# A change to a kernel

A Trainium2 kernel in raw Bass. Each change is traced through the code before it is run; then its result is given, and at the end why.

## The inputs

From the reference program:

~~~python
kernel_name = 'mk_dlrm_tower_d1_rec_r8_5a60a1'
~~~

The reference program's inputs, by name, type and shape:

~~~text
r_dense_proj: float32 [512, 128]
ids: int32 [512, 26]
tbl_0: float32 [1250, 128]
tbl_1: float32 [12500, 128]
tbl_2: float32 [1000, 128]
tbl_3: float32 [1000, 128]
tbl_4: float32 [1250, 128]
tbl_5: float32 [1250, 128]
tbl_6: float32 [1000, 128]
tbl_7: float32 [1000, 128]
tbl_8: float32 [1000, 128]
tbl_9: float32 [12500, 128]
tbl_10: float32 [125000, 128]
tbl_11: float32 [12500, 128]
tbl_12: float32 [1250, 128]
tbl_13: float32 [12500, 128]
tbl_14: float32 [12500, 128]
tbl_15: float32 [12500, 128]
tbl_16: float32 [1250, 128]
tbl_17: float32 [12500, 128]
tbl_18: float32 [12500, 128]
tbl_19: float32 [1000, 128]
tbl_20: float32 [1250, 128]
tbl_21: float32 [1000, 128]
tbl_22: float32 [1250, 128]
tbl_23: float32 [1000, 128]
tbl_24: float32 [1250, 128]
tbl_25: float32 [1000, 128]
W_top1: float32 [607, 512]
b_top1: float32 [512]
W_top2: float32 [512, 256]
b_top2: float32 [256]
W_top3: float32 [256, 1]
~~~

## The kernel

This version passes the check below.

~~~python
from contextlib import ExitStack
import concourse.bass as bass
from concourse import mybir
F32 = mybir.dt.float32
F32R = mybir.dt.float32r
I32 = mybir.dt.int32
ALU = mybir.AluOpType
ACT = mybir.ActivationFunctionType
P = 128
TILES = 4
D = 128
FEATURES = 26
VECS = FEATURES + 1
NPAIRS = VECS * (VECS - 1) // 2
S = 4
QUAD = P // S
GROUPS = P // S
UNIT = 8
UNITS = GROUPS // UNIT
GBANKS = 2
HID1, HID2 = 512, 256
HP = 125
ROUNDS = [[2], [3], [6, 7], [8, 19], [21, 23], [0, 4], [5, 12], [25]]
NK = [8, 8, 8, 8, 8, 10, 10, 8]
NR = len(ROUNDS)
WIDE = 2
ONEHOT = [f for fs in ROUNDS for f in fs]
FIRST_OF = [sum(len(fs) for fs in ROUNDS[:r]) for r in range(NR)]
NH = len(ONEHOT)
MAXK = max(NK)
GATHERED = [f for f in range(FEATURES) if f not in ONEHOT]
BATCHES = [GATHERED[0:4], GATHERED[4:7], GATHERED[7:10], GATHERED[10:13]]
NB = len(BATCHES)
MAXB = max(len(b) for b in BATCHES)
PIECE = 2
PIECES = [(r, i) for r in range(NR) for i in range(NK[r] // PIECE)]
TSLOTS = 3
PSLOTS = 3
HOTS = PIECE * PSLOTS
GSLOTS = 6
AFTER_HOT = {(0, 1, 0): 7, (0, 1, 2): 11, (0, 2, 1): 15}
AFTER_GRAM = {(3, 1, 0): 1, (3, 1, 1): 2, (3, 1, 2): 3, (3, 2, 0): 4, (3, 2, 1): 5, (3, 2, 2): 6, (3, 3, 0): 7,
              (3, 3, 1): 8}
FBANKS = 4
WARM_UPS = 18
SLOT_OF = [0] + [f + 1 for f in GATHERED] + [f + 1 for f in ONEHOT]
FIRST_GATHERED = 1
FIRST_HOT = 1 + len(GATHERED)
HALF = VECS // 2
PAIR_COLS = HALF + 1
THIRDS = 3
THIRD = VECS // THIRDS
KROWS = THIRD * PAIR_COLS
def order_of_work():
    def gram(t, *units):
        return [("gram", t, u) for u in units]
    def batch(t, i):
        return [("batch", t, i)]
    def hot(r):
        return [("hot", r)]
    out = hot(0) + hot(1) + hot(2) + [("dense",)] + batch(0, 0) + hot(3) + batch(0, 1) + batch(0, 2)
    out += hot(4) + batch(0, 3) + hot(5) + batch(1, 0) + batch(1, 1) + hot(6) + batch(1, 2) + batch(1, 3)
    out += hot(7) + batch(2, 0) + gram(0, 0, 1, 2, 3) + batch(2, 1)
    out += gram(1, 0) + batch(2, 2) + [("turn", 0)] + gram(1, 1) + [("l1", 0)] + gram(1, 2) + [("h1t", 0)]
    out += batch(2, 3) + gram(1, 3) + [("l2", 0)] + gram(2, 0) + [("turn", 1)] + batch(3, 0) + gram(2, 1)
    out += [("l1", 1)] + gram(2, 2) + [("h1t", 1)] + batch(3, 1) + gram(2, 3) + [("l2", 1)] + batch(3, 2)
    out += [("turn", 2)] + batch(3, 3) + gram(3, 0) + [("l1", 2)] + gram(3, 1) + [("h1t", 2)] + gram(3, 2)
    out += [("l2", 2)] + gram(3, 3) + [("turn", 3), ("l1", 3), ("h1t", 3), ("l2", 3)]
    return out
STEPS = order_of_work()
FILLS = []
for step in STEPS:
    if step[0] == "hot":
        FILLS += [("fill", FIRST_OF[step[1]] + k) for k in range(len(ROUNDS[step[1]]))]
    elif step[0] in ("dense", "batch"):
        FILLS.append(step)
FILL_OF = {s: i for i, s in enumerate(FILLS)}
assert sorted(FILLS) == sorted([("dense",)] + [("fill", o) for o in range(NH)]
                               + [("batch", t, i) for t in range(TILES) for i in range(NB)])
LAST_FILL = [max(i for i, s in enumerate(FILLS) if s[0] != "batch" or s[1] == t) for t in range(TILES)]
BY_DVE = [s[0] == "batch" and i > FILL_OF["fill", NH - 1] for i, s in enumerate(FILLS)]
L2_BANK = FBANKS - 1
BANK_OF = [i % FBANKS if i <= FILL_OF["fill", NH - 1] else (i - FILL_OF["fill", NH - 1]) % (FBANKS - 1)
           for i in range(len(FILLS))]
FORMER = [max([j for j in range(i) if BANK_OF[j] == BANK_OF[i]], default=None) for i in range(len(FILLS))]
LAST_IN_L2 = max(i for i in range(len(FILLS)) if BANK_OF[i] == L2_BANK)
LANDS = [16 * sum(len(BATCHES[m % NB]) for m in range(n % GSLOTS, n + 1, GSLOTS)) for n in range(TILES * NB)]
def piece(r, i):
    return PIECES.index((r, i))
BC_LANDS = [16 * (r // TSLOTS + 1) for r in range(NR)]
TABLE_LANDS = [32 * sum(len(ROUNDS[m]) for m in range(r % TSLOTS, r + 1, TSLOTS)) for r in range(NR)]
def build(nc, ins, out):
    tables = [ins[f"tbl_{f}"] for f in range(FEATURES)]
    W1, W2 = ins["W_top1"], ins["W_top2"]
    assert all(tables[f].shape[0] == HP * NK[r] for r in range(NR) for f in ROUNDS[r])
    with ExitStack() as ctx:
        def sb(name, shape, dt):
            return ctx.enter_context(nc.sbuf_tensor(name, shape, dt))
        def sem(name):
            return ctx.enter_context(nc.semaphore(name))
        vec = sb("vec", [P, TILES, P, QUAD], F32)
        gathered = sb("gathered", [P, GSLOTS, MAXB, D], F32)
        dense = sb("dense", [P, TILES, D], F32)
        dense_t = sb("dense_t", [P, TILES, P], F32)
        ids_sb = sb("ids_sb", [P, TILES, FEATURES], I32)
        ident = sb("ident", [P, P], F32)
        row_id8_i = sb("row_id8_i", [P, 8], I32)
        row_id8 = sb("row_id8", [P, 8], F32)
        row_id10_i = sb("row_id10_i", [P, 10], I32)
        row_id10 = sb("row_id10", [P, 10], F32)
        tab_raw = sb("tab_raw", [P, TSLOTS, WIDE, MAXK * D], F32)
        ids_bc = sb("ids_bc", [P, TSLOTS, WIDE, TILES * P], I32)
        tab_hi = sb("tab_hi", [P, PSLOTS, WIDE, PIECE * D], F32R)
        tab_lo = sb("tab_lo", [P, PSLOTS, WIDE, PIECE * D], F32R)
        hot = sb("hot", [P, HOTS, WIDE, TILES * P], F32R)
        w1_raw = sb("w1_raw", [P, THIRDS, HID1], F32)
        w1_hi = sb("w1_hi", [P, THIRDS, HID1], F32R)
        w1_lo = sb("w1_lo", [P, THIRDS, HID1], F32R)
        w1_dense = sb("w1_dense", [P, HID1], F32)
        w1_second = sb("w1_second", [P, HID1], F32)
        w2_sb = sb("w2_sb", [P, 4, HID2], F32)
        b2_sb = sb("b2_sb", [1, HID2], F32)
        ones = sb("ones", [1, P], F32)
        ones_r = sb("ones_r", [1, P], F32R)
        b2_hi = sb("b2_hi", [1, HID2], F32R)
        b2_lo = sb("b2_lo", [1, HID2], F32R)
        w3_bc = sb("w3_bc", [P, HID2], F32)
        second = sb("second", [P, PAIR_COLS], I32)
        pairs = sb("pairs", [P, 2, PAIR_COLS, GROUPS], F32)
        by_sample = sb("by_sample", [P, 2, QUAD, PAIR_COLS], F32)
        turned_hi = sb("turned_hi", [P, 2, THIRDS, P], F32R)
        turned_lo = sb("turned_lo", [P, 2, THIRDS, P], F32R)
        h1 = sb("h1", [P, HID1], F32)
        h1t = sb("h1t", [P, 4, P], F32)
        y = sb("y", [P, TILES], F32)
        fill_ps = ctx.enter_context(nc.psum_tensor("fill_ps", [P, FBANKS, 512], F32))
        gram_ps = ctx.enter_context(nc.psum_tensor("gram_ps", [P, GBANKS, 512], F32))
        l1_ps = ctx.enter_context(nc.psum_tensor("l1_ps", [P, HID1], F32))
        turn_ps = ctx.enter_context(nc.psum_tensor("turn_ps", [P, 4, P], F32))
        l2_out = fill_ps[:, L2_BANK, 0:HID2]
        ids_landed = sem("ids_landed")
        dense_landed = sem("dense_landed")
        w1_landed = [sem(f"w1_landed{k}") for k in range(THIRDS)]
        dense_w1_landed = sem("dense_w1_landed")
        w2_landed = sem("w2_landed")
        w3_landed = sem("w3_landed")
        b2_landed = sem("b2_landed")
        second_landed = sem("second_landed")
        first_half_landed = sem("first_half_landed")
        table_landed = [sem(f"table_landed{i}") for i in range(TSLOTS)]
        bc_landed = [sem(f"bc_landed{i}") for i in range(TSLOTS)]
        batch_landed = [sem(f"batch_landed{i}") for i in range(GSLOTS)]
        ident_zeroed = sem("ident_zeroed")
        ident_made = sem("ident_made")
        row_ids_made = sem("row_ids_made")
        row_ids_cast = sem("row_ids_cast")
        pads_zeroed = sem("pads_zeroed")
        pairs_zeroed = sem("pairs_zeroed")
        bias_rows_set = sem("bias_rows_set")
        ones_set = sem("ones_set")
        tab_hi_made = sem("tab_hi_made")
        tab_lo_made = sem("tab_lo_made")
        hot_made = sem("hot_made")
        piece_used = sem("piece_used")
        fill_made = sem("fill_made")
        dense_turned = sem("dense_turned")
        fill_copied_act = sem("fill_copied_act")
        fill_copied_dve = sem("fill_copied_dve")
        gram_made = sem("gram_made")
        first_taken = sem("first_taken")
        second_taken = sem("second_taken")
        by_sample_made = sem("by_sample_made")
        turned = sem("turned")
        turned_hi_made = sem("turned_hi_made")
        turned_lo_made = sem("turned_lo_made")
        w1_summed = sem("w1_summed")
        w1_hi_made = sem("w1_hi_made")
        w1_lo_made = sem("w1_lo_made")
        b2_split = sem("b2_split")
        l1_made = sem("l1_made")
        h1_made = sem("h1_made")
        h1t_made = sem("h1t_made")
        h1t_copied = sem("h1t_copied")
        l2_made = sem("l2_made")
        y_made = sem("y_made")
        out_written = sem("out_written")
        def fill_copy(copy, step, bank):
            src = fill_ps[:, bank, :]
            if step[0] == "fill":
                return copy(vec[:, :, :, FIRST_HOT + step[1]].rearrange("p t (g s) -> p t g s", s=S),
                            src.rearrange("p (s g t) -> p t g s", t=TILES, s=S))
            if step[0] == "dense":
                return copy(vec[:, :, :, 0].rearrange("p t (g s) -> p t g s", s=S),
                            src.rearrange("p (t s g) -> p t g s", t=TILES, s=S))
            n = len(BATCHES[step[2]])
            first = FIRST_GATHERED + sum(len(b) for b in BATCHES[:step[2]])
            return copy(vec[:, step[1], :, first:first + n].rearrange("p (g s) n -> p g s n", s=S),
                        src[:, 0:n * P].rearrange("p (n s g) -> p g s n", n=n, s=S))
        def wait_copied(eng, i):
            n = sum(BY_DVE[:i + 1])
            eng.wait_ge(fill_copied_act, i + 1 - n)
            if n:
                eng.wait_ge(fill_copied_dve, n)
        def wait_piece_used(eng, c):
            r, i = PIECES[c]
            if i == NK[r] // PIECE - 1:
                eng.wait_ge(fill_made, FILL_OF["fill", FIRST_OF[r] + len(ROUNDS[r]) - 1] + 1)
            else:
                eng.wait_ge(piece_used, c + 1 - r)
        def gram_block(i, columns):
            return gram_ps[:, i % GBANKS, 0:UNIT * VECS].rearrange("p (g a) -> p a g", g=UNIT)[:, columns, :]
        def pair_block(t, u, columns):
            return pairs[:, t % 2, columns, UNIT * u:UNIT * (u + 1)]
        block = ctx.enter_context(nc.Block())
        @block.sync
        def _(sp):
            def load_tables(r):
                slot = r % TSLOTS
                if r >= TSLOTS:
                    sp.wait_ge(hot_made, PIECE * (piece(r - TSLOTS, 0) + NK[r - TSLOTS] // PIECE))
                n = len(ROUNDS[r])
                own_ids = ins["ids_hot"][FIRST_OF[r]:FIRST_OF[r] + n, :].rearrange("(o n) q -> o (n q)", o=1)
                sp.dma_start(ids_bc[:, slot, 0:n, :].rearrange("p n q -> p (n q)"),
                             own_ids.to_broadcast([P, n * TILES * P])).then_inc(bc_landed[slot], 16)
                if r >= TSLOTS:
                    sp.wait_ge(tab_lo_made, piece(r - TSLOTS, 0) + NK[r - TSLOTS] // PIECE)
                for k, f in enumerate(ROUNDS[r]):
                    src = tables[f].rearrange("(p k) d -> p (k d)", p=HP)
                    first = NK[0] // 2 * D if r == 0 else 0
                    for a, b in ((0, 112), (112, HP)):
                        sp.dma_start(tab_raw[a:b, slot, k, first:NK[r] * D], src[a:b, first:]) \
                            .then_inc(table_landed[slot], 16)
            sp.dma_start(ids_sb[:], ins["ids"].rearrange("(q t) f -> q t f", t=TILES)).then_inc(ids_landed, 16)
            for r in range(NR):
                load_tables(r)
                if r == TSLOTS - 1:
                    sp.dma_start(dense[:], ins["r_dense_proj"].rearrange("(q t) d -> q t d", t=TILES)) \
                        .then_inc(dense_landed, 16)
                if r == NR - 2:
                    for k in range(THIRDS):
                        sp.dma_start(w1_raw[:, k, :], ins["w1_pairs"][k]).then_inc(w1_landed[k], 16)
            sp.dma_start(w1_dense[:], W1[0:D, :]).then_inc(dense_w1_landed, 16)
            sp.dma_start(w1_second[:], W1[D + NPAIRS:D + NPAIRS + D, :]).then_inc(dense_w1_landed, 16)
            sp.dma_start(second[:], ins["second"]).then_inc(second_landed, 16)
            sp.dma_start(w2_sb[:], W2.rearrange("(k p) n -> p k n", p=P)).then_inc(w2_landed, 16)
            sp.dma_start(b2_sb[:], ins["b_top2"].rearrange("(a n) -> a n", a=1)).then_inc(b2_landed, 16)
            sp.dma_start(w3_bc[:], ins["W_top3"].rearrange("n o -> o n").to_broadcast([P, HID2])) \
                .then_inc(w3_landed, 16)
            sp.wait_ge(y_made, TILES)
            sp.dma_start(out.rearrange("(q t) o -> q (t o)", t=TILES), y[:]).then_inc(out_written, 16)
            sp.wait_ge(out_written, 16)
        @block.gpsimd
        def _(pool):
            nc.gpsimd.iota(row_id8_i[:], pattern=[[1, 8]], base=0, channel_multiplier=8).then_inc(row_ids_made, 1)
            nc.gpsimd.iota(row_id10_i[:], pattern=[[1, 10]], base=0, channel_multiplier=10) \
                .then_inc(row_ids_made, 1)
            nc.gpsimd.memset(ident[:], 0.0).then_inc(ident_zeroed, 1)
            pool.wait_ge(ident_zeroed, 1)
            nc.gpsimd.affine_select(out=ident[:], in_=ident[:], compare_op=ALU.not_equal, fill=1.0, base=0,
                                    pattern=[[-1, P]], channel_multiplier=1).then_inc(ident_made, 1)
            pool.wait_ge(ids_landed, 16)
            for t in range(TILES):
                for i in range(NB):
                    n = t * NB + i
                    if n >= GSLOTS:
                        pool.wait_ge(fill_made, FILL_OF["batch", (n - GSLOTS) // NB, (n - GSLOTS) % NB] + 1)
                    for j, f in enumerate(BATCHES[i]):
                        if (t, i, j) in AFTER_HOT:
                            pool.wait_ge(hot_made, AFTER_HOT[t, i, j])
                        if (t, i, j) in AFTER_GRAM:
                            pool.wait_ge(gram_made, AFTER_GRAM[t, i, j])
                        pool.indirect_dma_start(
                            out=gathered[:, n % GSLOTS, j, :], out_offset=None, in_=tables[f],
                            in_offset=bass.IndirectOffsetOnAxis(ap=ids_sb[:, t, f:f + 1], axis=0),
                        ).then_inc(batch_landed[n % GSLOTS], 16)
        @block.scalar
        def _(act):
            half = NK[0] // 2 * D
            for a, b in ((0, 112), (112, HP)):
                act.dma_start(tab_raw[a:b, 0, 0, 0:half],
                              tables[ONEHOT[0]].rearrange("(p k) d -> p (k d)", p=HP)[a:b, 0:half]) \
                    .then_inc(first_half_landed, 16)
            def split_piece(c):
                r, i = PIECES[c]
                if r == 0 and i == 0:
                    act.wait_ge(first_half_landed, 32)
                elif i == (NK[r] // PIECE // 2 if r == 0 else 0):
                    act.wait_ge(table_landed[r % TSLOTS], TABLE_LANDS[r])
                if c >= PSLOTS:
                    wait_piece_used(act, c - PSLOTS)
                n = len(ROUNDS[r])
                nc.scalar.copy(tab_hi[0:HP, c % PSLOTS, 0:n, :],
                               tab_raw[0:HP, r % TSLOTS, 0:n, PIECE * D * i:PIECE * D * (i + 1)]) \
                    .then_inc(tab_hi_made, 1)
            def copy_fill(i):
                act.wait_ge(fill_made, i + 1)
                if FILLS[i] == ("dense",):
                    nc.scalar.copy(dense_t[:], fill_ps[:, BANK_OF[i], :].rearrange("p (t q) -> p t q", t=TILES)) \
                        .then_inc(dense_turned, 1)
                fill_copy(nc.scalar.copy, FILLS[i], BANK_OF[i]).then_inc(fill_copied_act, 1)
            for c in range(PSLOTS):
                split_piece(c)
            for step in STEPS:
                kind = step[0]
                if kind == "hot":
                    r = step[1]
                    for i in range(NK[r] // PIECE - 1):
                        if piece(r, i) + PSLOTS < len(PIECES):
                            split_piece(piece(r, i) + PSLOTS)
                    for k in range(len(ROUNDS[r])):
                        copy_fill(FILL_OF["fill", FIRST_OF[r] + k])
                    if piece(r, NK[r] // PIECE - 1) + PSLOTS < len(PIECES):
                        split_piece(piece(r, NK[r] // PIECE - 1) + PSLOTS)
                    if r >= NR - THIRDS:
                        k = r - (NR - THIRDS)
                        act.wait_ge(w1_landed[k], 16)
                        nc.scalar.copy(w1_hi[:, k, :], w1_raw[:, k, :]).then_inc(w1_hi_made, 1)
                elif step in FILL_OF and not BY_DVE[FILL_OF[step]]:
                    copy_fill(FILL_OF[step])
                elif kind == "gram":
                    _, t, u = step
                    i = UNITS * t + u
                    act.wait_ge(gram_made, i + 1)
                    if i == 0:
                        act.wait_ge(pairs_zeroed, 1)
                    if t >= 2 and u == 0:
                        act.wait_ge(by_sample_made, t - 1)
                    nc.scalar.copy(pair_block(t, u, slice(0, PAIR_COLS)), gram_block(i, slice(HALF, VECS))) \
                        .then_inc(first_taken, 1)
                elif kind == "turn":
                    t = step[1]
                    act.wait_ge(turned, t + 1)
                    if t == 0:
                        act.wait_ge(bias_rows_set, 2)
                    if t >= 2:
                        act.wait_ge(l1_made, t - 1)
                    nc.scalar.copy(turned_hi[0:KROWS, t % 2, :, :], turn_ps[0:KROWS, 0:THIRDS, :]) \
                        .then_inc(turned_hi_made, 1)
                elif kind == "l1":
                    t = step[1]
                    act.wait_ge(l1_made, t + 1)
                    if t >= 1:
                        act.wait_ge(h1t_made, t)
                    nc.scalar.activation(h1[:], l1_ps[:], ACT.Relu).then_inc(h1_made, 1)
                elif kind == "h1t":
                    t = step[1]
                    act.wait_ge(h1t_made, t + 1)
                    if t >= 1:
                        act.wait_ge(l2_made, t)
                    nc.scalar.copy(h1t[:], turn_ps[:]).then_inc(h1t_copied, 1)
        @block.vector
        def _(dve):
            dve.wait_ge(row_ids_made, 2)
            nc.vector.tensor_copy(row_id8[:], row_id8_i[:]).then_inc(row_ids_cast, 1)
            nc.vector.tensor_copy(row_id10[:], row_id10_i[:]).then_inc(row_ids_cast, 1)
            nc.vector.memset(vec[:, :, :, VECS:QUAD], 0.0).then_inc(pads_zeroed, 1)
            dve.wait_ge(row_ids_cast, 2)
            for c, (r, i) in enumerate(PIECES):
                row_id, n, slot = row_id8 if NK[r] == 8 else row_id10, len(ROUNDS[r]), r % TSLOTS
                if i == 0:
                    dve.wait_ge(bc_landed[slot], BC_LANDS[r])
                if c >= PSLOTS:
                    wait_piece_used(dve, c - PSLOTS)
                for k in range(PIECE):
                    j = PIECE * i + k
                    nc.vector.tensor_scalar(hot[0:HP, (PIECE * c + k) % HOTS, 0:n, :], ids_bc[0:HP, slot, 0:n, :],
                                            row_id[0:HP, j:j + 1], None, ALU.is_equal).then_inc(hot_made, 1)
                dve.wait_ge(tab_hi_made, c + 1)
                nc.vector.tensor_tensor(tab_lo[0:HP, c % PSLOTS, 0:n, :],
                                        tab_raw[0:HP, slot, 0:n, PIECE * D * i:PIECE * D * (i + 1)],
                                        tab_hi[0:HP, c % PSLOTS, 0:n, :].bitcast(F32), ALU.subtract) \
                    .then_inc(tab_lo_made, 1)
            nc.vector.memset(pairs[:], 0.0).then_inc(pairs_zeroed, 1)
            nc.vector.memset(turned_hi[96:P, :, :, :].bitcast(F32), 1.0).then_inc(bias_rows_set, 1)
            nc.vector.memset(turned_lo[96:P, :, :, :].bitcast(F32), 0.0).then_inc(bias_rows_set, 1)
            nc.vector.memset(ones[:], 1.0).then_inc(ones_set, 1)
            dve.wait_ge(dense_w1_landed, 32)
            nc.vector.tensor_tensor(w1_dense[:], w1_dense[:], w1_second[:], ALU.add).then_inc(w1_summed, 1)
            dve.wait_ge(ones_set, 1)
            dve.wait_ge(b2_landed, 16)
            nc.vector.tensor_copy(ones_r[:], ones[:]).then_inc(b2_split, 1)
            nc.vector.tensor_copy(b2_hi[:], b2_sb[:]).then_inc(b2_split, 1)
            dve.wait_ge(b2_split, 2)
            nc.vector.tensor_tensor(b2_lo[:], b2_sb[:], b2_hi[:].bitcast(F32), ALU.subtract).then_inc(b2_split, 1)
            for k in range(THIRDS):
                dve.wait_ge(w1_hi_made, k + 1)
                nc.vector.tensor_tensor(w1_lo[:, k, :], w1_raw[:, k, :], w1_hi[:, k, :].bitcast(F32),
                                        ALU.subtract).then_inc(w1_lo_made, 1)
            dve.wait_ge(second_landed, 16)
            for step in STEPS:
                kind = step[0]
                if step in FILL_OF and BY_DVE[FILL_OF[step]]:
                    i = FILL_OF[step]
                    dve.wait_ge(fill_made, i + 1)
                    fill_copy(nc.vector.tensor_copy, step, BANK_OF[i]).then_inc(fill_copied_dve, 1)
                elif kind == "gram":
                    _, t, u = step
                    i = UNITS * t + u
                    dve.wait_ge(first_taken, i + 1)
                    nc.vector.copy_predicated(pair_block(t, u, slice(0, HALF)),
                                              second[:, 0:HALF].unsqueeze(2).to_broadcast([P, HALF, UNIT]),
                                              gram_block(i, slice(0, HALF))).then_inc(second_taken, 1)
                    if u == UNITS - 1:
                        dve.wait_ge(second_taken, i + 1)
                        if t >= 2:
                            dve.wait_ge(turned, t - 1)
                        nc.vector.transpose(by_sample[:, t % 2, :, :].rearrange("p n a -> p a n"),
                                            pairs[:, t % 2, :, :]) \
                            .then_inc(by_sample_made, 1)
                elif kind == "turn":
                    t = step[1]
                    dve.wait_ge(turned_hi_made, t + 1)
                    if t == 0:
                        dve.wait_ge(bias_rows_set, 2)
                    if t >= 2:
                        dve.wait_ge(l1_made, t - 1)
                    nc.vector.tensor_tensor(turned_lo[0:KROWS, t % 2, :, :], turn_ps[0:KROWS, 0:THIRDS, :],
                                            turned_hi[0:KROWS, t % 2, :, :].bitcast(F32), ALU.subtract) \
                        .then_inc(turned_lo_made, 1)
                elif kind == "l2":
                    t = step[1]
                    dve.wait_ge(l2_made, t + 1)
                    if t == 0:
                        dve.wait_ge(w3_landed, 16)
                    nc.vector.scalar_tensor_tensor(out=l2_out, in0=l2_out, scalar=0.0,
                                                   in1=w3_bc[:], op0=ALU.max, op1=ALU.mult,
                                                   accum_out=y[:, t:t + 1]).then_inc(y_made, 1)
        @block.tensor
        def _(pe):
            pe.wait_ge(ident_made, 1)
            for _ in range(WARM_UPS):
                nc.tensor.transpose(turn_ps[:, 0, :], ident[:], ident[:])
            for step in STEPS:
                kind = step[0]
                if kind == "hot":
                    r = step[1]
                    n, fills = len(ROUNDS[r]), [FILL_OF["fill", FIRST_OF[r] + k] for k in range(len(ROUNDS[r]))]
                    for i in range(NK[r] // PIECE):
                        c, last_piece = piece(r, i), i == NK[r] // PIECE - 1
                        for f in range(n):
                            if i == 0 and FORMER[fills[f]] is not None:
                                wait_copied(pe, FORMER[fills[f]])
                            into = fill_ps[:, BANK_OF[fills[f]], :]
                            for k in range(PIECE):
                                if f == 0:
                                    pe.wait_ge(hot_made, PIECE * c + k + 1)
                                    pe.wait_ge(tab_lo_made, c + 1)
                                first, last = i == 0 and k == 0, last_piece and k == PIECE - 1
                                one_hot = hot[0:HP, (PIECE * c + k) % HOTS, f, :]
                                nc.tensor.matmul(into, tab_hi[0:HP, c % PSLOTS, f, k * D:(k + 1) * D], one_hot,
                                                 start=first, stop=False)
                                used = nc.tensor.matmul(into, tab_lo[0:HP, c % PSLOTS, f, k * D:(k + 1) * D],
                                                        one_hot, start=False, stop=last)
                            if last_piece:
                                used.then_inc(fill_made, 1)
                            elif f == n - 1:
                                used.then_inc(piece_used, 1)
                elif kind in ("dense", "batch"):
                    i = FILL_OF[step]
                    into = fill_ps[:, BANK_OF[i], :]
                    if FORMER[i] is not None:
                        wait_copied(pe, FORMER[i])
                    if kind == "dense":
                        pe.wait_ge(dense_landed, 16)
                        vectors = [dense[:, t, :] for t in range(TILES)]
                    else:
                        n = step[1] * NB + step[2]
                        pe.wait_ge(batch_landed[n % GSLOTS], LANDS[n])
                        vectors = [gathered[:, n % GSLOTS, j, :] for j in range(len(BATCHES[step[2]]))]
                    for j, v in enumerate(vectors):
                        last = nc.tensor.transpose(into[:, j * P:(j + 1) * P], v, ident[:])
                    last.then_inc(fill_made, 1)
                elif kind == "gram":
                    _, t, u = step
                    i = UNITS * t + u
                    if i == 0:
                        pe.wait_ge(pads_zeroed, 1)
                    if u == 0:
                        wait_copied(pe, LAST_FILL[t])
                    if i >= GBANKS:
                        pe.wait_ge(second_taken, i - GBANKS + 1)
                    for g in range(UNIT):
                        for s in range(S):
                            own = vec[:, t, S * (UNIT * u + g) + s, :]
                            last = nc.tensor.matmul(
                                gram_ps[QUAD * s:QUAD * (s + 1), i % GBANKS, g * VECS:(g + 1) * VECS],
                                own, own[:, 0:VECS], start=True, stop=True)
                    last.then_inc(gram_made, 1)
                elif kind == "turn":
                    t = step[1]
                    pe.wait_ge(by_sample_made, t + 1)
                    if t >= 1:
                        pe.wait_ge(h1t_copied, t)
                    for k in range(THIRDS):
                        last = nc.tensor.transpose(turn_ps[0:KROWS, k, :],
                                                   by_sample[:, t % 2, THIRD * k:THIRD * (k + 1), :]
                                                   .rearrange("p n a -> p (n a)"), ident[:])
                    last.then_inc(turned, 1)
                elif kind == "l1":
                    t = step[1]
                    if t == 0:
                        pe.wait_ge(w1_summed, 1)
                        pe.wait_ge(dense_turned, 1)
                        pe.wait_ge(w1_hi_made, THIRDS)
                        pe.wait_ge(w1_lo_made, THIRDS)
                    else:
                        pe.wait_ge(h1_made, t)
                    nc.tensor.matmul(l1_ps[:], dense_t[:, t, :], w1_dense[:], start=True, stop=False)
                    pe.wait_ge(turned_hi_made, t + 1)
                    for k in range(THIRDS):
                        nc.tensor.matmul(l1_ps[:], turned_hi[:, t % 2, k, :], w1_hi[:, k, :], start=False, stop=False)
                        nc.tensor.matmul(l1_ps[:], turned_hi[:, t % 2, k, :], w1_lo[:, k, :], start=False, stop=False)
                    pe.wait_ge(turned_lo_made, t + 1)
                    for k in range(THIRDS):
                        last = nc.tensor.matmul(l1_ps[:], turned_lo[:, t % 2, k, :], w1_hi[:, k, :], start=False,
                                                stop=(k == THIRDS - 1))
                    last.then_inc(l1_made, 1)
                elif kind == "h1t":
                    t = step[1]
                    pe.wait_ge(h1_made, t + 1)
                    pe.wait_ge(turned_lo_made, t + 1)
                    for k in range(4):
                        last = nc.tensor.transpose(turn_ps[:, k, :], h1[:, k * P:(k + 1) * P], ident[:])
                    last.then_inc(h1t_made, 1)
                elif kind == "l2":
                    t = step[1]
                    if t == 0:
                        pe.wait_ge(b2_split, 3)
                        pe.wait_ge(w2_landed, 16)
                        wait_copied(pe, LAST_IN_L2)
                    else:
                        pe.wait_ge(y_made, t)
                    nc.tensor.matmul(l2_out, ones_r[:], b2_hi[:], start=True, stop=False)
                    nc.tensor.matmul(l2_out, ones_r[:], b2_lo[:], start=False, stop=False)
                    pe.wait_ge(h1t_copied, t + 1)
                    for k in range(4):
                        last = nc.tensor.matmul(l2_out, h1t[:, k, :], w2_sb[:, k, :],
                                                start=False, stop=(k == 3))
                    last.then_inc(l2_made, 1)
def takes_second(n, k):
    return k < HALF and k < n <= k + HALF
def second_columns(np):
    own = np.zeros((QUAD, PAIR_COLS), np.int32)
    for n in range(VECS):
        for k in range(PAIR_COLS):
            own[n, k] = takes_second(n, k)
    return np.tile(own, (S, 1))
def pair_rows(np, w1, b1):
    laid = np.zeros((THIRDS, P, w1.shape[1]), w1.dtype)
    row_of = {}
    for m in range(VECS):
        for n in range(m + 1, VECS):
            row_of[m, n] = D + len(row_of)
    for n in range(VECS):
        for k in range(PAIR_COLS):
            m = k if takes_second(n, k) else k + HALF
            if 1 <= (n - m) % VECS <= HALF:
                a, b = sorted((SLOT_OF[m], SLOT_OF[n]))
                laid[n // THIRD, PAIR_COLS * (n % THIRD) + k] = w1[row_of.pop((a, b))]
    assert not row_of
    laid[0, KROWS] = b1
    return laid
def kernel(**inputs):
    import numpy as np
    import concourse.bacc as bacc
    from concourse.bass_utils import run_bass_kernel_spmd as run
    nc = bacc.Bacc("TRN2", target_bir_lowering=False, num_devices=1)
    arrays, aps = {}, {}
    laid_out = {name: np.ascontiguousarray(a) for name, a in inputs.items()}
    laid_out["ids_hot"] = np.ascontiguousarray(laid_out["ids"][:, ONEHOT].T)
    laid_out["w1_pairs"] = pair_rows(np, laid_out["W_top1"], laid_out["b_top1"])
    laid_out["second"] = second_columns(np)
    for name, a in laid_out.items():
        arrays[f"in_{name}"] = a
        aps[name] = nc.dram_tensor(f"in_{name}", a.shape, mybir.dt.from_np(a.dtype), kind="ExternalInput").ap()
    out = nc.dram_tensor("out_y", (TILES * P, 1), F32, kind="ExternalOutput").ap()
    build(nc, aps, out)
    r = run(nc, [arrays], core_ids=[0])
    return r.results[0]["out_y"]
~~~

## The check

Each version is built for the chip and then run in the instruction-level simulator with its race detector on. The run must end, and the outputs must be finite and agree with the reference within bounds. A version can fail by a data race, a semaphore race, a deadlock, NaN or inf, wrong values, a read of memory that it has not written, or a refusal by the build. The simulator fills memory that was never written with NaN and refuses most reads of bytes that still belong to an earlier tile.

## Change 1, to the kernel above

~~~diff
--- before.py
+++ after.py
@@ -20,8 +20,8 @@
 GBANKS = 2
 HID1, HID2 = 512, 256
 HP = 125
-ROUNDS = [[2], [3], [6, 7], [8, 19], [21, 23], [0, 4], [5, 12], [25]]
-NK = [8, 8, 8, 8, 8, 10, 10, 8]
+ROUNDS = [[2], [3], [6], [7, 8], [19, 21], [23, 25], [0, 4], [5, 12]]
+NK = [8, 8, 8, 8, 8, 8, 10, 10]
 NR = len(ROUNDS)
 WIDE = 2
 ONEHOT = [f for fs in ROUNDS for f in fs]
@@ -42,7 +42,7 @@
 AFTER_GRAM = {(3, 1, 0): 1, (3, 1, 1): 2, (3, 1, 2): 3, (3, 2, 0): 4, (3, 2, 1): 5, (3, 2, 2): 6, (3, 3, 0): 7,
               (3, 3, 1): 8}
 FBANKS = 4
-WARM_UPS = 18
+WARM_UPS = 16
 SLOT_OF = [0] + [f + 1 for f in GATHERED] + [f + 1 for f in ONEHOT]
 FIRST_GATHERED = 1
 FIRST_HOT = 1 + len(GATHERED)
@@ -63,9 +63,9 @@
     out += hot(7) + batch(2, 0) + gram(0, 0, 1, 2, 3) + batch(2, 1)
     out += gram(1, 0) + batch(2, 2) + [("turn", 0)] + gram(1, 1) + [("l1", 0)] + gram(1, 2) + [("h1t", 0)]
     out += batch(2, 3) + gram(1, 3) + [("l2", 0)] + gram(2, 0) + [("turn", 1)] + batch(3, 0) + gram(2, 1)
-    out += [("l1", 1)] + gram(2, 2) + [("h1t", 1)] + batch(3, 1) + gram(2, 3) + [("l2", 1)] + batch(3, 2)
-    out += [("turn", 2)] + batch(3, 3) + gram(3, 0) + [("l1", 2)] + gram(3, 1) + [("h1t", 2)] + gram(3, 2)
-    out += [("l2", 2)] + gram(3, 3) + [("turn", 3), ("l1", 3), ("h1t", 3), ("l2", 3)]
+    out += [("l1", 1)] + gram(2, 2) + [("h1t", 1)] + batch(3, 1) + batch(3, 2) + gram(2, 3) + batch(3, 3)
+    out += [("l2", 1), ("turn", 2)] + gram(3, 0) + [("l1", 2)] + gram(3, 1) + [("h1t", 2)] + gram(3, 2, 3)
+    out += [("l2", 2), ("turn", 3), ("l1", 3), ("h1t", 3), ("l2", 3)]
     return out
 STEPS = order_of_work()
 FILLS = []
@@ -79,9 +79,11 @@
                                + [("batch", t, i) for t in range(TILES) for i in range(NB)])
 LAST_FILL = [max(i for i, s in enumerate(FILLS) if s[0] != "batch" or s[1] == t) for t in range(TILES)]
 BY_DVE = [s[0] == "batch" and i > FILL_OF["fill", NH - 1] for i, s in enumerate(FILLS)]
+HALF_TILES = TILES // 2
 L2_BANK = FBANKS - 1
-BANK_OF = [i % FBANKS if i <= FILL_OF["fill", NH - 1] else (i - FILL_OF["fill", NH - 1]) % (FBANKS - 1)
-           for i in range(len(FILLS))]
+LAST_HOT = FILL_OF["fill", NH - 1]
+FREED = [b for b in [(LAST_HOT + 1 + k) % FBANKS for k in range(FBANKS)] if b != L2_BANK]
+BANK_OF = [i % FBANKS if i <= LAST_HOT else FREED[(i - LAST_HOT - 1) % len(FREED)] for i in range(len(FILLS))]
 FORMER = [max([j for j in range(i) if BANK_OF[j] == BANK_OF[i]], default=None) for i in range(len(FILLS))]
 LAST_IN_L2 = max(i for i in range(len(FILLS)) if BANK_OF[i] == L2_BANK)
 LANDS = [16 * sum(len(BATCHES[m % NB]) for m in range(n % GSLOTS, n + 1, GSLOTS)) for n in range(TILES * NB)]
@@ -121,9 +123,6 @@
         w2_sb = sb("w2_sb", [P, 4, HID2], F32)
         b2_sb = sb("b2_sb", [1, HID2], F32)
         ones = sb("ones", [1, P], F32)
-        ones_r = sb("ones_r", [1, P], F32R)
-        b2_hi = sb("b2_hi", [1, HID2], F32R)
-        b2_lo = sb("b2_lo", [1, HID2], F32R)
         w3_bc = sb("w3_bc", [P, HID2], F32)
         second = sb("second", [P, PAIR_COLS], I32)
         pairs = sb("pairs", [P, 2, PAIR_COLS, GROUPS], F32)
@@ -146,7 +145,7 @@
         w3_landed = sem("w3_landed")
         b2_landed = sem("b2_landed")
         second_landed = sem("second_landed")
-        first_half_landed = sem("first_half_landed")
+        first_piece_landed = sem("first_piece_landed")
         table_landed = [sem(f"table_landed{i}") for i in range(TSLOTS)]
         bc_landed = [sem(f"bc_landed{i}") for i in range(TSLOTS)]
         batch_landed = [sem(f"batch_landed{i}") for i in range(GSLOTS)]
@@ -166,6 +165,7 @@
         dense_turned = sem("dense_turned")
         fill_copied_act = sem("fill_copied_act")
         fill_copied_dve = sem("fill_copied_dve")
+        second_half_copied = sem("second_half_copied")
         gram_made = sem("gram_made")
         first_taken = sem("first_taken")
         second_taken = sem("second_taken")
@@ -176,7 +176,6 @@
         w1_summed = sem("w1_summed")
         w1_hi_made = sem("w1_hi_made")
         w1_lo_made = sem("w1_lo_made")
-        b2_split = sem("b2_split")
         l1_made = sem("l1_made")
         h1_made = sem("h1_made")
         h1t_made = sem("h1t_made")
@@ -184,11 +183,11 @@
         l2_made = sem("l2_made")
         y_made = sem("y_made")
         out_written = sem("out_written")
-        def fill_copy(copy, step, bank):
+        def fill_copy(copy, step, bank, first=0, last=TILES):
             src = fill_ps[:, bank, :]
             if step[0] == "fill":
-                return copy(vec[:, :, :, FIRST_HOT + step[1]].rearrange("p t (g s) -> p t g s", s=S),
-                            src.rearrange("p (s g t) -> p t g s", t=TILES, s=S))
+                return copy(vec[:, first:last, :, FIRST_HOT + step[1]].rearrange("p t (g s) -> p t g s", s=S),
+                            src.rearrange("p (s g t) -> p t g s", t=TILES, s=S)[:, first:last])
             if step[0] == "dense":
                 return copy(vec[:, :, :, 0].rearrange("p t (g s) -> p t g s", s=S),
                             src.rearrange("p (t s g) -> p t g s", t=TILES, s=S))
@@ -201,6 +200,8 @@
             eng.wait_ge(fill_copied_act, i + 1 - n)
             if n:
                 eng.wait_ge(fill_copied_dve, n)
+            if i >= LAST_HOT:
+                eng.wait_ge(second_half_copied, 1)
         def wait_piece_used(eng, c):
             r, i = PIECES[c]
             if i == NK[r] // PIECE - 1:
@@ -226,11 +227,10 @@
                     sp.wait_ge(tab_lo_made, piece(r - TSLOTS, 0) + NK[r - TSLOTS] // PIECE)
                 for k, f in enumerate(ROUNDS[r]):
                     src = tables[f].rearrange("(p k) d -> p (k d)", p=HP)
-                    first = NK[0] // 2 * D if r == 0 else 0
+                    first = PIECE * D if r == 0 else 0
                     for a, b in ((0, 112), (112, HP)):
                         sp.dma_start(tab_raw[a:b, slot, k, first:NK[r] * D], src[a:b, first:]) \
                             .then_inc(table_landed[slot], 16)
-            sp.dma_start(ids_sb[:], ins["ids"].rearrange("(q t) f -> q t f", t=TILES)).then_inc(ids_landed, 16)
             for r in range(NR):
                 load_tables(r)
                 if r == TSLOTS - 1:
@@ -258,6 +258,12 @@
             pool.wait_ge(ident_zeroed, 1)
             nc.gpsimd.affine_select(out=ident[:], in_=ident[:], compare_op=ALU.not_equal, fill=1.0, base=0,
                                     pattern=[[-1, P]], channel_multiplier=1).then_inc(ident_made, 1)
+            pool.wait_ge(ident_made, 1)
+            nc.gpsimd.memset(turned_hi[96:P, :, :, :].bitcast(F32), 1.0).then_inc(bias_rows_set, 1)
+            pool.wait_ge(bias_rows_set, 1)
+            nc.gpsimd.memset(turned_lo[96:P, :, :, :].bitcast(F32), 0.0).then_inc(bias_rows_set, 1)
+            nc.gpsimd.memset(ones[:], 1.0).then_inc(ones_set, 1)
+            pool.wait_ge(bias_rows_set, 2)
             pool.wait_ge(ids_landed, 16)
             for t in range(TILES):
                 for i in range(NB):
@@ -275,16 +281,16 @@
                         ).then_inc(batch_landed[n % GSLOTS], 16)
         @block.scalar
         def _(act):
-            half = NK[0] // 2 * D
             for a, b in ((0, 112), (112, HP)):
-                act.dma_start(tab_raw[a:b, 0, 0, 0:half],
-                              tables[ONEHOT[0]].rearrange("(p k) d -> p (k d)", p=HP)[a:b, 0:half]) \
-                    .then_inc(first_half_landed, 16)
+                act.dma_start(tab_raw[a:b, 0, 0, 0:PIECE * D],
+                              tables[ONEHOT[0]].rearrange("(p k) d -> p (k d)", p=HP)[a:b, 0:PIECE * D]) \
+                    .then_inc(first_piece_landed, 16)
+            act.dma_start(ids_sb[:], ins["ids"].rearrange("(q t) f -> q t f", t=TILES)).then_inc(ids_landed, 16)
             def split_piece(c):
                 r, i = PIECES[c]
                 if r == 0 and i == 0:
-                    act.wait_ge(first_half_landed, 32)
-                elif i == (NK[r] // PIECE // 2 if r == 0 else 0):
+                    act.wait_ge(first_piece_landed, 32)
+                elif i == (1 if r == 0 else 0):
                     act.wait_ge(table_landed[r % TSLOTS], TABLE_LANDS[r])
                 if c >= PSLOTS:
                     wait_piece_used(act, c - PSLOTS)
@@ -297,7 +303,8 @@
                 if FILLS[i] == ("dense",):
                     nc.scalar.copy(dense_t[:], fill_ps[:, BANK_OF[i], :].rearrange("p (t q) -> p t q", t=TILES)) \
                         .then_inc(dense_turned, 1)
-                fill_copy(nc.scalar.copy, FILLS[i], BANK_OF[i]).then_inc(fill_copied_act, 1)
+                fill_copy(nc.scalar.copy, FILLS[i], BANK_OF[i], 0, HALF_TILES if i == LAST_HOT else TILES) \
+                    .then_inc(fill_copied_act, 1)
             for c in range(PSLOTS):
                 split_piece(c)
             for step in STEPS:
@@ -354,6 +361,7 @@
             nc.vector.tensor_copy(row_id8[:], row_id8_i[:]).then_inc(row_ids_cast, 1)
             nc.vector.tensor_copy(row_id10[:], row_id10_i[:]).then_inc(row_ids_cast, 1)
             nc.vector.memset(vec[:, :, :, VECS:QUAD], 0.0).then_inc(pads_zeroed, 1)
+            nc.vector.memset(pairs[:], 0.0).then_inc(pairs_zeroed, 1)
             dve.wait_ge(row_ids_cast, 2)
             for c, (r, i) in enumerate(PIECES):
                 row_id, n, slot = row_id8 if NK[r] == 8 else row_id10, len(ROUNDS[r]), r % TSLOTS
@@ -370,18 +378,11 @@
                                         tab_raw[0:HP, slot, 0:n, PIECE * D * i:PIECE * D * (i + 1)],
                                         tab_hi[0:HP, c % PSLOTS, 0:n, :].bitcast(F32), ALU.subtract) \
                     .then_inc(tab_lo_made, 1)
-            nc.vector.memset(pairs[:], 0.0).then_inc(pairs_zeroed, 1)
-            nc.vector.memset(turned_hi[96:P, :, :, :].bitcast(F32), 1.0).then_inc(bias_rows_set, 1)
-            nc.vector.memset(turned_lo[96:P, :, :, :].bitcast(F32), 0.0).then_inc(bias_rows_set, 1)
-            nc.vector.memset(ones[:], 1.0).then_inc(ones_set, 1)
+            dve.wait_ge(fill_made, LAST_HOT + 1)
+            fill_copy(nc.vector.tensor_copy, FILLS[LAST_HOT], BANK_OF[LAST_HOT], HALF_TILES, TILES) \
+                .then_inc(second_half_copied, 1)
             dve.wait_ge(dense_w1_landed, 32)
             nc.vector.tensor_tensor(w1_dense[:], w1_dense[:], w1_second[:], ALU.add).then_inc(w1_summed, 1)
-            dve.wait_ge(ones_set, 1)
-            dve.wait_ge(b2_landed, 16)
-            nc.vector.tensor_copy(ones_r[:], ones[:]).then_inc(b2_split, 1)
-            nc.vector.tensor_copy(b2_hi[:], b2_sb[:]).then_inc(b2_split, 1)
-            dve.wait_ge(b2_split, 2)
-            nc.vector.tensor_tensor(b2_lo[:], b2_sb[:], b2_hi[:].bitcast(F32), ALU.subtract).then_inc(b2_split, 1)
             for k in range(THIRDS):
                 dve.wait_ge(w1_hi_made, k + 1)
                 nc.vector.tensor_tensor(w1_lo[:, k, :], w1_raw[:, k, :], w1_hi[:, k, :].bitcast(F32),
@@ -475,7 +476,9 @@
                     i = UNITS * t + u
                     if i == 0:
                         pe.wait_ge(pads_zeroed, 1)
-                    if u == 0:
+                    if u == 0 and LAST_FILL[t] == LAST_HOT and t < HALF_TILES:
+                        pe.wait_ge(fill_copied_act, LAST_HOT + 1)
+                    elif u == 0:
                         wait_copied(pe, LAST_FILL[t])
                     if i >= GBANKS:
                         pe.wait_ge(second_taken, i - GBANKS + 1)
@@ -525,13 +528,13 @@
                 elif kind == "l2":
                     t = step[1]
                     if t == 0:
-                        pe.wait_ge(b2_split, 3)
+                        pe.wait_ge(ones_set, 1)
+                        pe.wait_ge(b2_landed, 16)
                         pe.wait_ge(w2_landed, 16)
                         wait_copied(pe, LAST_IN_L2)
                     else:
                         pe.wait_ge(y_made, t)
-                    nc.tensor.matmul(l2_out, ones_r[:], b2_hi[:], start=True, stop=False)
-                    nc.tensor.matmul(l2_out, ones_r[:], b2_lo[:], start=False, stop=False)
+                    nc.tensor.matmul(l2_out, ones[:], b2_sb[:], start=True, stop=False)
                     pe.wait_ge(h1t_copied, t + 1)
                     for k in range(4):
                         last = nc.tensor.matmul(l2_out, h1t[:, k, :], w2_sb[:, k, :],
~~~

### Trace

1. The diff, hunk by hunk.
 - `ROUNDS`, `NK`: the 13 one-hot features are regrouped 1,1,1,2,2,2,2,2, and the ten-piece tables move to rounds 6 and 7.
 - `WARM_UPS`: 18 to 16 transposes into `turn_ps`.
 - `order_of_work`: batches (3,2) and (3,3), `l2` 1 and the last grams move.
 - `HALF_TILES`, `LAST_HOT`, `FREED`, `BANK_OF`: new bank rotation after the last one-hot fill.
 - `ones_r`, `b2_hi`, `b2_lo`, `b2_split` go; the second layer's bias becomes one matmul on `ones` and `b2_sb`.
 - `first_half_landed` becomes `first_piece_landed`, covering 256 columns of `tab_raw`.
 - `second_half_copied`, `fill_copy(first, last)`: the copy of fill `LAST_HOT` is divided between ScalarE and VectorE; `wait_copied` gains a wait.
 - The `ids_sb` load moves to the ScalarE queue.
 - The `turned_hi`, `turned_lo` and `ones` memsets move to GpSimd; the `pairs` memset moves earlier on VectorE.
 - Grams of tiles 0 and 1 wait only for `fill_copied_act`.

2. Regrouping. `ONEHOT` holds the same set {2,3,6,7,8,19,21,23,25,0,4,5,12}, so `GATHERED` and `BATCHES` are unchanged at 4,3,3,3. Features 0, 4, 5 and 12 keep NK 10 and the rest 8, so the shape assert holds as before. `PIECES` has 6·4 + 2·5 = 34 entries. `SLOT_OF` and `pair_rows` follow `ONEHOT` order, and so does `FIRST_HOT + step[1]`. Values remain consistent.

3. Pieces. Piece 0 is read by `split_piece(0)` after `first_piece_landed` reaches 32 (two DMAs); piece 1 waits `table_landed[0]` at `TABLE_LANDS[0]` = 32. Sync writes columns from 256 and ScalarE's DMA writes 0:256: disjoint. VectorE's `tab_lo` read follows `tab_hi_made`, which follows those waits. Middle trip, c = 12 (r = 3, i = 0): `wait_piece_used(9)` is r = 2, i = 1, so `piece_used` ≥ 9 + 1 − 2 = 8, and pieces 0..9 that are not last number 8. Last trip, c = 33: `wait_piece_used(30)` is r = 7, i = 1, needing 24; pieces 0..30 less seven last pieces make 24. Correct.

4. Can ScalarE block before the fill it must copy? At round r it splits up to `piece(r, last-1) + 3`, which is beyond the round's last piece (in the last round, up to the last piece itself), before `copy_fill`. PE has all it needs. The loop is live.

5. Fill numbering: hots 0,1,2; dense 3; batch(0,0) 4; hot 3 at 5,6; batches 7,8; hot 4 at 9,10; batch 11; hot 5 at 12,13; batches 14,15; hot 6 at 16,17; batches 18,19; hot 7 at 20,21. `LAST_HOT` = 21, bank 1. `FREED` = banks 2,0,1. Fill 22 goes to bank 2 (former 18), 23 to bank 0 (former 20), 24 to bank 1 (former 21). Overwriting bank 1 by fill 24 calls `wait_copied(21)`: `fill_copied_act` ≥ 22 and `second_half_copied` ≥ 1. Both halves are covered. `LAST_IN_L2` = 19, copied by ScalarE alone; the bank then belongs to `l2_out`.

6. `gram(0,0)` waits `fill_copied_act` ≥ 22. Is tile 0 complete then? `LAST_FILL[0]` and `LAST_FILL[1]` are both 21, and ScalarE wrote `vec[:, 0:2, ...]` for it. VectorE writes `vec[:, 2:4, ...]`, bytes that grams of tiles 0 and 1 do not read. Tile 2 takes the `wait_copied` branch, which includes `second_half_copied`. No SBUF race.

7. VectorE stops at `dve.wait_ge(fill_made, LAST_HOT + 1)`. Does PE need VectorE before 22? Fills up to 21 need hot pieces, already issued by VectorE, and ScalarE copies, since `BY_DVE` is false up to 21. No cycle. Waits on `w1_landed` depend on Sync, whose round 6 load needs only round 3 pieces.

8. The divided copy on PSUM. ScalarE: `act.wait_ge(fill_made, i + 1)`, with i = 21, then a copy from `fill_ps[:, 1, :]` of t = 0:2. VectorE: `dve.wait_ge(fill_made, LAST_HOT + 1)`, then a `tensor_copy` from `fill_ps[:, BANK_OF[LAST_HOT], :]` of t = 2:4. The bank layout is `"p (s g t)"`, so the halves interleave in one 2 KiB bank over all 128 partitions. Does anything order the two reads? VectorE's preceding instruction is the last `tab_lo` subtract, finished before PE's last matmul. Its wait is met by the same increment as ScalarE's. ScalarE does nothing between piece 33's split and the copies of fills 20 and 21. Neither engine waits for `fill_copied_act` or `second_half_copied`.

9. Are two reads harmless? The Trainium skill, on PSUM, states that every pairing of two different engines on one bank and quadrant raises `PSUM_COLLISION`, a ScalarE read with a VectorE read included, even at disjoint columns, and that colliding readers mostly get wrong data. Elsewhere the kernel orders its pairs: `dve.wait_ge(first_taken, i + 1)` for grams and `dve.wait_ge(turned_hi_made, t + 1)` for turns. This pair alone has no such edge, so the suspicion stands.

10. Could ScalarE be late enough to separate them? It may still be copying fill 20 when `fill_made` reaches 22. Fill 20 finishes in PE just before 21's last four matmuls, so ScalarE's copy of 20 may occupy the start of VectorE's copy. That leaves the overlap to timing, and an unordered pair remains.

11. Moved memsets. GpSimd writes SBUF only: `turned_hi[96:P]`, `turned_lo[96:P]`, `ones`. ScalarE and VectorE each wait `bias_rows_set` ≥ 2 at turn 0 before writing rows 96..125; rows 126 and 127 keep 1.0 and 0.0. PE reads after `turned_hi_made` and `turned_lo_made`. The increments come from one engine with a wait between, so value 1 has one meaning. `ones` is covered by `pe.wait_ge(ones_set, 1)`, `b2_sb` by `b2_landed` ≥ 16. Both are F32 [1, ·] operands, a legal pair. No reader of `b2_split` is left.

12. `ids_sb`: the ScalarE queue increments `ids_landed` by 16; GpSimd still waits 16. `pairs_zeroed` is still awaited by ScalarE at gram 0.

13. The tail. PE: batch(3,3), `l2` 1 (`y_made` ≥ 1, `h1t_copied` ≥ 2), turn 2 (`by_sample_made` ≥ 3), grams, l1 2, h1t 2, grams 14 and 15 (`second_taken` ≥ 13, 14), `l2` 2. VectorE issues gram(2,3) with its transpose, batch(3,3), `l2` 1, turn 2 in the same order. `AFTER_GRAM` asks at most 8 grams, all of tiles 0 and 1, before batch(3,3). No cycle.

14. Weighing: counts, slots, deadlock and coverage of bytes all close. The remaining fault is the unordered ScalarE and VectorE read of bank 1 after `fill_made` 22, a PSUM bank conflict. A doubt remains whether the check counts two reads as a conflict; the chip does. The forecast is a bank conflict reported as a race, with a pass the main alternative.

Verdict before the run: it fails with a data race (chance of passing: 42 in 100).

### Result

The version failed with a data race.

~~~text
PsumBankConflict: PSUM bank conflict (core 0): Activation READ(fill_ps) and the earlier DVE READ(fill_ps) both use PSUM bank 1, partitions 0-31, and nothing orders them: the earlier instruction is DVE instruction #107 and engine Activation is only synchronized with DVE instructions through #106.
Prior Instruction I-684 : DVE TensorCopy wait:S[fill_made]>=22 out=[dt.float32@vec_set+8218:[[16384, 128], [32, 256]]] in=[dt.float32@fill_ps_set+514:[[2048, 128], [1, 2], [4, 32], [128, 4]]]  update:S[second_half_copied]++1
Current Instruction I-429 : ACT TensorCopy wait:S[fill_made]>=22 out=[dt.float32@vec_set+26:[[16384, 128], [32, 256]]] in=[dt.float32@fill_ps_set+512:[[2048, 128], [1, 2], [4, 32], [128, 4]]]  update:S[fill_copied_act]++1
~~~

## Trying a fix

Steps 8 to 10 found this fault: DVE I-684 and Activation I-429 both wait `fill_made` >= 22 and read bank 1 unordered. The repair must order VectorE's half behind ScalarE's, whose increment takes `fill_copied_act` to 22; delaying ScalarE instead would delay grams of tiles 0 and 1.

~~~diff
--- before.py
+++ after.py
@@ -379,5 +379,5 @@
                                         tab_hi[0:HP, c % PSLOTS, 0:n, :].bitcast(F32), ALU.subtract) \
                     .then_inc(tab_lo_made, 1)
-            dve.wait_ge(fill_made, LAST_HOT + 1)
+            dve.wait_ge(fill_copied_act, LAST_HOT + 1)
             fill_copy(nc.vector.tensor_copy, FILLS[LAST_HOT], BANK_OF[LAST_HOT], HALF_TILES, TILES) \
                 .then_inc(second_half_copied, 1)
~~~

`fill_copied_act` reaches 22 only when ScalarE has finished its half of fill 21, which itself waited for `fill_made` 22, so PE's write stays ordered too. All 34 pieces are already issued by VectorE at that point, so ScalarE needs nothing later from it and no cycle forms. Fill 24 still waits for both halves. The remaining risk is a second fault hidden behind this one, in the moved memsets or the reordered tail; the trace found none. Chance of passing: 88 in 100.

The patched version passed the check.

The run confirms that waiting for ScalarE's `fill_copied_act` increment orders VectorE's half; the patched version was not run on a chip. The patch cures the fault. It gives up the overlap of the two halves but keeps the division and the early release of the grams of tiles 0 and 1. The other place to mend is ScalarE's copy, made to wait for `second_half_copied`, which would hold those grams back.

## Why change 1 failed

The deciding rule is stated by the message and by the Trainium skill's PSUM page: accesses by two engines to one bank and quadrant conflict unless something keeps them apart in time, even two reads of disjoint columns. Before the change, ScalarE alone made this copy, so it had no second reader to be ordered against.

A chip would be exposed too: that page reports mostly wrong data when such accesses overlap. Whether they overlap here was not tried on a chip.

The trace in hindsight. The forecast was right, and steps 8 and 9, which decided it, hold. "Ten-piece tables" in step 1 is a misnomer, since an `NK` of 10 with `PIECE` 2 gives five pieces, as step 2 counts. The result settles the doubt of step 14 whether the check counts two reads: it does. Step 10's delay by the copy of fill 20 is a timing guess and gives no ordering. The patched version supplies the edge that step 8 looked for and leaves the rest of the change, which then passes, as the trace of the counts, banks and moved memsets expected.

To carry over. When a copy out of PSUM is divided between ScalarE and VectorE, check that a semaphore orders the two reads if they share a bank and quadrant; disjoint columns and disjoint destinations do not separate them. The same holds for any accesses, reads or writes, by two different engines among TensorE, ScalarE and VectorE.
